# A change to a kernel

A Trainium2 kernel in Tile for eight cores. Each change is traced through the code before it is run; then its result is given, and at the end why.

## The inputs

From the reference program:

~~~python
kernel_name = 'mk_adaln_d2_jaxref_r8_e86b7f'
~~~

The reference program's inputs, by name, type and shape, before any split over the cores:

~~~text
L0_attn_x: bfloat16 [8, 1024, 128]
L0_attn_Wq: bfloat16 [512, 128]
L0_attn_Wk: bfloat16 [512, 128]
L0_attn_Wv: bfloat16 [1024, 128]
L0_ffn_w_q: bfloat16 [128, 2048]
L0_ffn_bn_gamma: bfloat16 [2048]
L0_ffn_bn_beta: bfloat16 [2048]
L0_ffn_keys: bfloat16 [8, 32, 2, 128]
L0_ffn_down_embed: bfloat16 [1024, 128]
L0_ffn_up_embed: bfloat16 [1024, 128]
L0_c: bfloat16 [8, 128]
L0_wmod: bfloat16 [128, 768]
L1_attn_W_qkva: bfloat16 [384, 128]
L1_attn_gamma: bfloat16 [128]
L1_ffn_W_r: bfloat16 [128, 128]
L1_ffn_W_k: bfloat16 [128, 128]
L1_ffn_W_v: bfloat16 [128, 128]
L1_ffn_mu_r: bfloat16 [128]
L1_ffn_mu_k: bfloat16 [128]
L1_c: bfloat16 [8, 128]
L1_wmod: bfloat16 [128, 768]
~~~

## The kernel

This version passes the check below.

~~~python
import concourse.bass as bass
import concourse.tile as tile
from concourse import mybir
from concourse.masks import make_identity
FT = mybir.ActivationFunctionType
OP = mybir.AluOpType
AX = mybir.AxisListType
ET = mybir.EngineType
f32 = mybir.dt.float32
bf16 = mybir.dt.bfloat16
f16 = mybir.dt.float16
i32 = mybir.dt.int32
PSUM = bass.MemoryType.PSUM
ALL = [list(range(8))]
LN_EXP = "natural_log_exp_and_others"
def input_shard_spec():
    core = ("core_a", "core_b", "hbm")
    return {
        "L0_attn_x": (core, None, None),
        "L0_c": (core, None),
        "L1_c": (core, None),
    }
def kernel(tc: tile.TileContext, ins: dict, outs: list) -> None:
    nc = tc.nc
    V, S, G, P = nc.vector, nc.scalar, nc.gpsimd, nc.tensor
    out = outs[0]
    with (
        tc.tile_pool(name="const", bufs=1) as cp,
        tc.tile_pool(name="work", bufs=2) as wp,
        tc.tile_pool(name="psA", bufs=2, space=PSUM) as psA,
        tc.tile_pool(name="psB", bufs=2, space=PSUM) as psB,
        tc.tile_pool(name="psC", bufs=2, space=PSUM) as psC,
    ):
        def T(shape, dt, name, tag=None):
            return cp.tile(shape, dt, name=name, tag=tag or name)
        def W(shape, dt, name, bufs=2):
            return wp.tile(shape, dt, name=name, bufs=bufs)
        def A(shape=(128, 1024), dt=f32):
            return psA.tile(list(shape), dt, name="pA")
        def B(shape=(128, 512), dt=f32):
            return psB.tile(list(shape), dt, name="pB")
        def C(shape=(128, 512), dt=f32):
            return psC.tile(list(shape), dt, name="pC")
        def load(name, shape, src, eng):
            t = T(shape, bf16, name)
            eng.dma_start(out=t[:], in_=src)
            return t
        def flat(ap):
            return ap.rearrange("p a b -> p (a b)")
        def mid(ap, shape):
            return ap.unsqueeze(1).to_broadcast(shape)
        sy, sc_, gp = nc.sync, nc.scalar, nc.gpsimd
        x = load("x", [128, 8, 128], ins["L0_attn_x"][0].rearrange("(c p u) d -> p c u d", p=128, u=2), sy)
        c0 = load("c0", [128, 1], ins["L0_c"].rearrange("a k -> k a"), sc_)
        wm0 = load("wm0", [128, 768], ins["L0_wmod"][:, :], sc_)
        wq = load("wq", [128, 4, 128], ins["L0_attn_Wq"].rearrange("(g p) d -> p g d", p=128), sy)
        wk = load("wk", [128, 4, 128], ins["L0_attn_Wk"].rearrange("(g p) d -> p g d", p=128), sy)
        wv = load("wv", [128, 8, 128], ins["L0_attn_Wv"].rearrange("(g p) d -> p g d", p=128), sc_)
        S.preload_act_table_set(LN_EXP)
        ident = T([128, 128], bf16, "ident")
        make_identity(nc, ident[:])
        fq = load("fq", [128, 2048], ins["L0_ffn_w_q"][:, :], sy)
        dn = load("dn", [128, 8, 128], ins["L0_ffn_down_embed"].rearrange("(c p) d -> p c d", p=128), sy)
        keys = load("keys", [32, 8, 2, 128], ins["L0_ffn_keys"].rearrange("h k s d -> k h s d"), sy)
        gam = load("gam", [128, 16], ins["L0_ffn_bn_gamma"].rearrange("(c p) -> p c", p=128), sy)
        bet = load("bet", [128, 16], ins["L0_ffn_bn_beta"].rearrange("(c p) -> p c", p=128), sy)
        iotx = T([128, 16, 32], i32, "iotx")
        G.iota(iotx[:], pattern=[[0, 16], [1, 32]], base=0, channel_multiplier=0)
        up = T([128, 32, 128], bf16, "up")
        for k in range(4):
            gp.dma_start(out=up[k * 32:(k + 1) * 32], in_=ins["L0_ffn_up_embed"].rearrange("(i j) d -> j i d", j=32))
        c1 = load("c1", [128, 1], ins["L1_c"].rearrange("a k -> k a"), sy)
        wm1 = load("wm1", [128, 768], ins["L1_wmod"][:, :], sy)
        wa = load("wa", [128, 3, 128], ins["L1_attn_W_qkva"].rearrange("(c p) d -> p c d", p=128), sy)
        gm1 = load("gm1", [128, 1], ins["L1_attn_gamma"].rearrange("(p a) -> p a", a=1), sy)
        wst = T([128, 3, 128], bf16, "wst")
        for k, n in enumerate(("L1_ffn_W_r", "L1_ffn_W_k", "L1_ffn_W_v")):
            sy.dma_start(out=wst[:, k, :], in_=ins[n][:, :])
        mur = load("mur", [128, 1], ins["L1_ffn_mu_r"].rearrange("(p a) -> p a", a=1), sy)
        muk = load("muk", [128, 1], ins["L1_ffn_mu_k"].rearrange("(p a) -> p a", a=1), sy)
        eps = T([128, 1], f32, "eps")
        V.memset(eps[:], 1e-5)
        one1 = T([128, 1], f32, "one1")
        V.memset(one1[:], 1.0)
        c43 = T([128, 1], f32, "c43")
        V.memset(c43[:], 43.0)
        def rsqrt(dst, v, n):
            y, a = W([128, n], f32, "rs_y"), W([128, n], f32, "rs_a")
            V.tensor_scalar(y[:].bitcast(i32), v.bitcast(i32), -0.5, float(0x5F3759DF), OP.mult, OP.add)
            for k in range(3):
                V.tensor_tensor(a[:], y[:], y[:], OP.mult)
                V.scalar_tensor_tensor(a[:], a[:], -0.5, v, OP.mult, OP.mult)
                V.scalar_tensor_tensor(dst if k == 2 else y[:], a[:], 1.5, y[:], OP.add, OP.mult)
        def ln_coef(src, t0, n):
            st, mv = W([128, n, 6], f32, "ln_st"), W([128, n, 2], f32, "ln_mv")
            rs, nb = W([128, n], f32, "ln_rs"), W([128, n], f32, "ln_nb")
            for t in range(n):
                V.bn_stats(st[:, t, :], src[:, t0 + t, :])
                V.bn_aggr(mv[:, t, :], st[:, t, :])
            S.activation(rs[:], mv[:, :, 1], FT.Ln, bias=eps[:])
            S.activation(rs[:], rs[:], FT.Exp, scale=-0.5)
            V.scalar_tensor_tensor(nb[:], mv[:, :, 0], -1.0, rs[:], OP.mult, OP.mult)
            return rs, nb
        def normalize(dst, src, t0, n, rs, nb, on_act):
            for t in range(n):
                if on_act(t):
                    S.activation(dst[:, t0 + t, :], src[:, t0 + t, :], FT.Identity, bias=nb[:, t:t + 1], scale=rs[:, t:t + 1])
                else:
                    V.tensor_scalar(dst[:, t0 + t, :], src[:, t0 + t, :], rs[:, t:t + 1], nb[:, t:t + 1], OP.mult, OP.add)
        def mod_columns(c, wm, name):
            cf, sg = W([128, 1], f32, "cf"), W([128, 1], f32, "sg")
            V.tensor_copy(cf[:], c[:])
            S.activation(sg[:], cf[:], FT.Exp, scale=-1.0)
            V.tensor_scalar(sg[:], sg[:], 1.0, None, OP.add)
            V.reciprocal(sg[:], sg[:])
            rep = T([128, 128], bf16, name + "r", "mrep")
            V.tensor_tensor(sg[:], sg[:], cf[:], OP.mult)
            V.tensor_copy(rep[:], sg[:].to_broadcast([128, 128]))
            pc, mc = B(), T([128, 6], f32, name + "c")
            for k in range(6):
                P.matmul(pc[:, k:k + 1], wm[:, k * 128:(k + 1) * 128], rep[:, 0:1], start=True, stop=True)
            V.tensor_copy(mc[:], pc[:, 0:6])
            V.tensor_scalar(mc[:, 1:5:3], mc[:, 1:5:3], 1.0, None, OP.add)
            clamp(mc[:, 2:6:3], 2)
            return rep, mc
        def clamp(g, n):
            lo, hi = W([128, 128], f32, "cl_lo"), W([128, 128], f32, "cl_hi")
            V.tensor_scalar(lo[:, :n], g, -0.25, None, OP.min)
            V.scalar_tensor_tensor(hi[:, :n], g, 0.25, lo[:, :n], OP.max, OP.subtract)
            V.scalar_tensor_tensor(hi[:, :n], g, 0.0, hi[:, :n], OP.is_ge, OP.mult)
            V.tensor_tensor(g, hi[:, :n], lo[:, :n], OP.add)
        def mod_rows(rep, wm, blocks, name):
            pb = B()
            for i, k in enumerate(blocks):
                P.matmul(pb[:, i * 128:(i + 1) * 128], rep[:], wm[:, k * 128:(k + 1) * 128], start=True, stop=True)
            n = len(blocks)
            mf, mb = T([128, n, 128], f32, name + "f", "mrowf"), T([128, n, 128], bf16, name + "b")
            V.tensor_copy(flat(mf[:]), pb[:, 0:n * 128])
            for i, k in enumerate(blocks):
                if k in (1, 4):
                    V.tensor_scalar(mf[:, i, :], mf[:, i, :], 1.0, None, OP.add)
                if k in (2, 5):
                    clamp(mf[:, i, :], 128)
            V.tensor_copy(flat(mb[:]), flat(mf[:]))
            return mb
        def fold(mc, k, name):
            L = T([128, 128], bf16, name)
            V.tensor_scalar(L[:], ident[:], mc[:, k:k + 1], None, OP.mult)
            V.tensor_scalar(L[0:1, :], L[0:1, :], mc[0:1, k:k + 1], None, OP.subtract)
            V.tensor_copy(L[:, 0:1], mc[:, k - 1:k])
            return L
        def vcopy(d, s):
            V.tensor_copy(d, s)
        def scopy(d, s):
            S.copy(d, s)
        def transpose4(pool, dst, src, t0, n, evac):
            pt = pool((128, 512), src.dtype)
            for t in range(n):
                P.transpose(pt[:, t * 128:(t + 1) * 128], src[:, t0 + t, :], ident[:])
            evac(flat(dst[:, t0:t0 + n, :]), pt[:, 0:n * 128])
        rep0, mc0 = mod_columns(c0, wm0, "m0")
        xh, h1T = T([128, 8, 128], bf16, "xh"), T([128, 8, 128], bf16, "h1T", "hs")
        wqT, wkT = T([128, 4, 128], bf16, "wqT", "rlu"), T([128, 4, 128], bf16, "wkT", "ka")
        transpose4(C, wqT, wq, 0, 4, scopy)
        transpose4(C, wkT, wk, 0, 4, scopy)
        for t0 in (0, 4):
            rs, nb = ln_coef(x, t0, 4)
            normalize(xh, x, t0, 4, rs, nb, lambda t: t % 2 == 1)
            transpose4(B, h1T, xh, t0, 4, lambda d, s: V.tensor_scalar(d, s, mc0[:, 1:2], mc0[:, 0:1], OP.mult, OP.add))
        V.memset(xh[:, :, 0:1], 1.0)
        h1f = flat(h1T[:])
        QT, KT = T([128, 4, 1024], bf16, "QT"), T([128, 4, 1024], bf16, "KT")
        def project(w, dst, g, q, evac, pool):
            pq = pool()
            P.matmul(pq[:], w[:, g, :], h1f[:, q * 512:(q + 1) * 512], start=True, stop=True)
            evac(dst[:, g, q * 512:(q + 1) * 512], pq[:])
        project(wkT, KT, 0, 0, vcopy, C)
        project(wqT, QT, 0, 0, scopy, C)
        project(wkT, KT, 0, 1, vcopy, C)
        La = fold(mc0, 1, "La")
        dga = T([128, 128], bf16, "dga")
        V.tensor_scalar(dga[:], ident[:], mc0[:, 2:3], None, OP.mult)
        tw = T([128, 8, 128], bf16, "tw", "xn")
        wvx = T([128, 8, 129], bf16, "wvx")
        V.memset(wvx[:, :, 128:129], 0.0)
        V.memset(wvx[0:1, :, 128:129], 1.0)
        def value_weights_a(h0):
            pw = B()
            for h in range(4):
                P.matmul(pw[:, h * 128:(h + 1) * 128], wv[:, h0 + h, :], dga[:], start=True, stop=True)
            V.tensor_copy(flat(tw[:, h0:h0 + 4, :]), pw[:])
        def value_weights_b(h0):
            pw = B()
            P.matmul(pw[:], La[:], flat(tw[:, h0:h0 + 4, :]), start=True, stop=True)
            V.tensor_copy(wvx[:, h0:h0 + 4, 0:128], pw[:].rearrange("p (a b) -> p a b", a=4))
        Lt = fold(mc0, 4, "Lt")
        fx, fxT = T([128, 2048], bf16, "fx"), T([128, 16, 128], bf16, "fxT")
        dnT, dnx = T([128, 8, 128], bf16, "dnT", "o1"), T([128, 1024], bf16, "dnx")
        kT = T([128, 16, 32], bf16, "kT")
        def prep_fx(k):
            pg = B()
            P.matmul(pg[:], Lt[:], fq[:, k * 512:(k + 1) * 512], start=True, stop=True)
            V.tensor_copy(fx[:, k * 512:(k + 1) * 512], pg[:])
        def prep_fxT(k0):
            pg = B()
            for k in range(4):
                P.matmul(pg[:, k * 128:(k + 1) * 128], fq[:, (k0 + k) * 128:(k0 + k + 1) * 128], Lt[:], start=True, stop=True)
            V.tensor_copy(flat(fxT[:, k0:k0 + 4, :]), pg[:])
        def prep_dnx(k):
            pg = B()
            P.matmul(pg[:], Lt[:], flat(dnT[:])[:, k * 512:(k + 1) * 512], start=True, stop=True)
            V.tensor_copy(dnx[:, k * 512:(k + 1) * 512], pg[:])
        def prep_kT(s):
            pk = B((128, 512), bf16)
            for h in range(8):
                P.transpose(pk[:, h * 32:(h + 1) * 32], keys[:, h, s, :], ident[0:32, 0:32])
            V.tensor_copy(kT[:, s * 8:(s + 1) * 8, :], pk[:, 0:256].rearrange("p (a b) -> p a b", a=8))
        late = {}
        def prep_up():
            mb = mod_rows(rep0, wm0, (5,), "m0")
            for k in range(4):
                V.tensor_tensor(up[:, k * 8:(k + 1) * 8, :], up[:, k * 8:(k + 1) * 8, :], mid(mb[:, 0, :], [128, 8, 128]), OP.mult)
        def prep_l1_cols():
            late["rep1"], late["mc1"] = mod_columns(c1, wm1, "m1")
        def prep_l1_rows():
            late["mb1"] = mod_rows(late["rep1"], wm1, (0, 1, 5), "m1")
        waT, wT = T([128, 3, 128], bf16, "waT"), T([128, 3, 128], bf16, "wT")
        wsc, wvg = T([128, 4, 128], bf16, "wsc"), T([128, 128], bf16, "wvg")
        def prep_wa():
            gs = T([128, 1], f32, "gs")
            V.tensor_scalar(gs[:], gm1[:], float(128 ** 0.5), None, OP.mult)
            transpose4(B, waT, wa, 0, 3, lambda d, s: V.tensor_scalar(d, s, gs[:], None, OP.mult))
        def prep_wT():
            transpose4(B, wT, wst, 0, 3, vcopy)
            mus = T([128, 4], f32, "mus")
            V.tensor_copy(mus[:, 0:1], mur[:])
            V.tensor_copy(mus[:, 2:3], muk[:])
            V.tensor_scalar(mus[:, 1:2], mur[:], -1.0, 1.0, OP.mult, OP.add)
            V.tensor_scalar(mus[:, 3:4], muk[:], -1.0, 1.0, OP.mult, OP.add)
            for k in range(4):
                V.tensor_scalar(wsc[:, k, :], wT[:, k // 2, :], mus[:, k:k + 1], None, OP.mult)
            V.tensor_tensor(wvg[:], wT[:, 2, :], late["mb1"][:, 2, :], OP.mult)
        iot = T([128, 32, 128], f16, "iot")
        def prep_iota(k):
            V.tensor_copy(iot[:, k * 8:(k + 1) * 8, :], iotx[:, 0, k * 8:(k + 1) * 8].unsqueeze(2).to_broadcast([128, 8, 128]))
        x2 = T([128, 8, 128], f32, "x2")
        xh2, xT = T([128, 8, 128], bf16, "xh2"), T([128, 8, 128], bf16, "xT")
        def ln2(t0, on_act):
            rs, nb = ln_coef(x2, t0, 4)
            normalize(xh2, x2, t0, 4, rs, nb, on_act)
            V.memset(xh2[:, t0:t0 + 4, 0:1], 1.0)
        def out_proj(ots, q, g, tp, r):
            py = B()
            y = py[:, 0:258].rearrange("p (a b) -> p a b", a=2)
            for k in range(2):
                t = tp * 2 + k
                P.matmul(y[:, k, :], ots[r][:, t * 128:(t + 1) * 128], wvx[:, 2 * g + r, :], start=True, stop=True)
            rl = W([128, 2], f32, "rl", 4)
            V.reciprocal(rl[:], y[:, :, 128])
            for k in range(2):
                t = q * 4 + tp * 2 + k
                base = x[:, t, :] if g == 0 and r == 0 else x2[:, t, :]
                V.scalar_tensor_tensor(x2[:, t, :], y[:, k, 0:128], rl[:, k:k + 1], base, OP.mult, OP.add)
        fill = [lambda: project(wkT, KT, 1, 0, vcopy, B), lambda: value_weights_a(0), lambda: value_weights_a(4),
                lambda: value_weights_b(0), lambda: project(wqT, QT, 1, 0, vcopy, B), lambda: project(wkT, KT, 1, 1, vcopy, B),
                lambda: value_weights_b(4),
                lambda: project(wkT, KT, 2, 0, vcopy, B), lambda: project(wqT, QT, 2, 0, vcopy, B), lambda: project(wkT, KT, 2, 1, vcopy, B),
                lambda: project(wkT, KT, 3, 0, vcopy, B), lambda: project(wqT, QT, 3, 0, vcopy, B), lambda: project(wkT, KT, 3, 1, vcopy, B)]
        fill += [lambda g=g: project(wqT, QT, g, 1, vcopy, B) for g in range(4)]
        fill += [lambda k=k: prep_fx(k) for k in range(4)] + [lambda k=k: prep_fxT(4 * k) for k in range(4)]
        fill += [lambda t=t: transpose4(B, dnT, dn, t, 4, vcopy) for t in (0, 4)] + [lambda k=k: prep_dnx(k) for k in range(2)]
        fill += [lambda s=s: prep_kT(s) for s in range(2)] + [prep_up, prep_l1_cols, prep_l1_rows, prep_wa, prep_wT]
        fill += [lambda k=k: prep_iota(k) for k in range(4)]
        units = [(q, g, kt) for q in range(2) for g in range(4) for kt in range(8)]
        scs = {}
        def scores(n):
            q, g, kt = units[n]
            sc = A()
            for r in range(2):
                P.matmul(sc[:, r * 512:(r + 1) * 512], KT[r * 64:(r + 1) * 64, g, kt * 128:(kt + 1) * 128],
                         QT[r * 64:(r + 1) * 64, g, q * 512:(q + 1) * 512], start=True, stop=True)
            scs[n] = sc
        proj = []
        with tc.manual_schedule(engines={ET.PE}):
            scores(0)
            scores(1)
            for n, (q, g, kt) in enumerate(units):
                if kt == 0:
                    acc = [C() for _ in range(2)]
                pe = W([128, 1024], bf16, "gt", 3)
                S.activation(pe[:], scs.pop(n)[:], FT.Exp)
                if n + 2 < len(units):
                    scores(n + 2)
                for r in range(2):
                    P.matmul(acc[r][:], xh[:, kt, :], pe[:, r * 512:(r + 1) * 512], start=kt == 0, stop=kt == 7)
                if kt % 2 == 1 and proj:
                    proj.pop(0)()
                elif fill:
                    fill.pop(0)()
                if kt == 7:
                    ot = W([128, 2, 512], bf16, "m")
                    ots = [ot[:, r, :] for r in range(2)]
                    for r in range(2):
                        (S.copy if n == 63 and r == 1 else V.tensor_copy)(ots[r], acc[r][:])
                    proj += [lambda ots=ots, q=q, g=g, tp=tp, r=r: out_proj(ots, q, g, tp, r) for tp in range(2) for r in range(2)]
                    if (q, g) == (0, 3):
                        proj.append(lambda: ln2(0, lambda t: False))
                        proj.append(lambda: transpose4(B, xT, xh2, 0, 4, vcopy))
            while fill:
                fill.pop(0)()
            while proj:
                proj.pop(0)()
        ln2(4, lambda t: t % 2 == 1)
        pC = C()
        for t in range(8):
            P.matmul(pC[:, 0:128], xh2[:, t, :], xh2[:, t, :], start=t == 0, stop=t == 7)
        Cs = T([128, 128], bf16, "Cs")
        V.tensor_scalar(Cs[:], pC[:, 0:128], 1.0 / 8192, None, OP.mult)
        transpose4(C, xT, xh2, 4, 4, scopy)
        mine = T([128, 32], f32, "mine")
        for k0 in range(0, 16, 4):
            pg = B()
            for k in range(4):
                P.matmul(pg[:, k * 128:(k + 1) * 128], fx[:, (k0 + k) * 128:(k0 + k + 1) * 128], Cs[:], start=True, stop=True)
            for k in range(4):
                j = W([128, 128], bf16, "junk")
                V.scalar_tensor_tensor(j[:], pg[:, k * 128:(k + 1) * 128], 1.0, fxT[:, k0 + k, :], OP.mult, OP.mult,
                                       accum_out=mine[:, 16 + k0 + k:17 + k0 + k])
            S.copy(mine[:, k0:k0 + 4], pg[:].rearrange("p (a b) -> p a b", a=4)[:, :, 0])
        every = T([128, 8, 32], f32, "every")
        with tc.collective(replica_groups=ALL, shared_outs=[every[:]], sems=1) as cc:
            (recv,) = cc.sems
            inc = cc.remote_dma_broadcast_einops(every[:], mine[:], remote_sem=recv, repeat="R p f -> S p R f")
            cc.wait_inc(recv, inc, acquire=[every[:]])
        xq = xT[:].rearrange("p t (q s) -> p q t s", q=4)
        ga = T([128, 8, 32, 32], bf16, "ga")
        def gelu(i0):
            pa = A()
            for i in range(4):
                for q in range(4):
                    P.matmul(pa[q * 32:(q + 1) * 32, i * 256:(i + 1) * 256], dnx[:, (i0 + i) * 32:(i0 + i + 1) * 32], xq[:, q],
                             start=True, stop=True, tile_position=(0, q * 32))
            S.activation(ga[:, :, i0:i0 + 4, :].rearrange("p t i s -> p i t s"), pa[:].rearrange("p (i t s) -> p i t s", i=4, t=8), FT.Gelu_apprx_tanh)
        for k in range(3):
            gelu(4 * k)
        tot = T([128, 32], f32, "tot")
        V.tensor_reduce(tot[:], every[:].rearrange("p r f -> p f r"), AX.X, OP.add)
        var = T([128, 16], f32, "var")
        V.tensor_tensor(var[:], tot[:, 0:16], tot[:, 0:16], OP.mult)
        V.tensor_tensor(var[:], tot[:, 16:32], var[:], OP.subtract)
        V.tensor_scalar(var[:], var[:], 0.0, 1e-5, OP.max, OP.add)
        sc16, bi16 = T([128, 16], f32, "sc16"), T([128, 16], f32, "bi16")
        rsqrt(sc16[:], var[:], 16)
        V.tensor_tensor(sc16[:], sc16[:], gam[:], OP.mult)
        k2 = T([128, 16, 32], bf16, "k2")
        V.tensor_tensor(k2[:], kT[:], sc16[:].unsqueeze(2).to_broadcast([128, 16, 32]), OP.mult)
        V.tensor_tensor(bi16[:], tot[:, 0:16], sc16[:], OP.mult)
        zb = T([128, 16, 128], bf16, "zb")
        G.memset(zb[:], 0.0)
        V.tensor_tensor(zb[:, :, 0], bet[:], bi16[:], OP.subtract)
        pwe = C()
        for k in range(16):
            P.matmul(pwe[:, k * 32:(k + 1) * 32], fxT[:, k, :], k2[:, k, :], start=True, stop=False)
            P.matmul(pwe[:, k * 32:(k + 1) * 32], zb[:, k, :], kT[:, k, :], start=False, stop=True)
        we = T([128, 512], bf16, "we")
        V.tensor_copy(we[:], pwe[:])
        x3 = T([128, 8, 128], f32, "x3")
        identh = T([128, 128], f16, "identh")
        V.tensor_copy(identh[:], ident[:])
        sel, RO = {}, {}
        def select(c):
            X8, Y8 = W([128, 16, 8], f32, "X8"), W([128, 16, 8], f32, "Y8")
            for u in range(2):
                psim = C()
                P.matmul(psim[:], xT[:, 2 * c + u, :], we[:], start=True, stop=True)
                sx = W([128, 16, 32], i32, "sx")
                V.scalar_tensor_tensor(sx[:], psim[:].bitcast(i32).rearrange("p (a b) -> p a b", a=16), -32, iotx[:], OP.bitwise_and, OP.bitwise_or)
                for h in range(8):
                    V.max(X8[:, u * 8 + h, :], sx[:, h, :].bitcast(f32))
                for h in range(8):
                    V.max(Y8[:, u * 8 + h, :], sx[:, 8 + h, :].bitcast(f32))
            xi, yi = W([128, 16, 8], i32, "xi"), W([128, 16, 8], i32, "yi")
            V.tensor_scalar(xi[:], X8[:].bitcast(i32), 31, 5, OP.bitwise_and, OP.logical_shift_left)
            V.tensor_scalar(yi[:], Y8[:].bitcast(i32), 31, None, OP.bitwise_and)
            cand, cidx = W([128, 16, 20], f32, "cand"), W([128, 16, 20], i32, "cidx")
            for E, o, a, b, op in ((V, cand, X8, Y8, OP.add), (V, cidx, xi, yi, OP.bitwise_or)):
                E.tensor_tensor(o[:, :, 0:8], a[:, :, 0:1].to_broadcast([128, 16, 8]), b[:], op)
                E.tensor_tensor(o[:, :, 8:12], a[:, :, 1:2].to_broadcast([128, 16, 4]), b[:, :, 0:4], op)
                E.tensor_tensor(o[:, :, 12:16].rearrange("p h (a b) -> p h a b", a=2), a[:, :, 2:4].unsqueeze(3).to_broadcast([128, 16, 2, 2]),
                                b[:, :, 0:2].unsqueeze(2).to_broadcast([128, 16, 2, 2]), op)
                E.tensor_tensor(o[:, :, 16:20], a[:, :, 4:8], b[:, :, 0:1].to_broadcast([128, 16, 4]), op)
            V.scalar_tensor_tensor(cand[:].bitcast(i32), cand[:].bitcast(i32), -1024, cidx[:], OP.bitwise_and, OP.bitwise_or)
            best = W([128, 16, 8], f32, "best")
            for h in range(16):
                V.max(best[:, h, :], cand[:, h, :])
            d8, z = W([128, 16, 8], f32, "d8"), W([128, 16], f32, "z")
            V.tensor_tensor(d8[:], best[:], best[:, :, 0:1].to_broadcast([128, 16, 8]), OP.subtract)
            S.activation(d8[:], d8[:], FT.Exp)
            V.tensor_reduce(z[:], d8[:], AX.X, OP.add)
            V.reciprocal(z[:], z[:])
            pack = W([128, 3, 128], f16, "pack")
            V.tensor_tensor(pack[:, 0, :].rearrange("p (h k) -> p h k", k=8), d8[:], z[:].unsqueeze(2).to_broadcast([128, 16, 8]), OP.mult)
            ib = W([128, 2, 128], i32, "ib")
            bi = flat(best[:]).bitcast(i32)
            V.tensor_scalar(ib[:, 0, :], bi, 5, 31, OP.logical_shift_right, OP.bitwise_and)
            V.tensor_scalar(ib[:, 1, :], bi, 31, None, OP.bitwise_and)
            V.tensor_copy(pack[:, 1:3, :], ib[:])
            ppk = C((128, 512), f16)
            for k in range(3):
                P.transpose(ppk[:, k * 128:(k + 1) * 128], pack[:, k, :], identh[:])
            pkT = W([128, 3, 128], f16, "pkT")
            S.copy(flat(pkT[:]), ppk[:, 0:384])
            sel[c] = pkT
        def build(c):
            pkT = sel.pop(c)
            O = T([128, 32, 128], f16, "O%d" % c, ("QT", "KT")[c % 2])
            sh = [128, 32, 128]
            V.tensor_tensor(O[:], iot[:], mid(pkT[:, 1, :], sh), OP.is_equal)
            R2 = W([128, 32, 128], f16, "R2", 2)
            for k in range(0, 32, 8):
                R = W([128, 8, 128], f16, "R")
                V.tensor_tensor(R[:], iot[:, k:k + 8, :], mid(pkT[:, 2, :], [128, 8, 128]), OP.is_equal)
                V.tensor_tensor(R2[:, k:k + 8, :], R[:], mid(pkT[:, 0, :], [128, 8, 128]), OP.mult)
            RO[c] = (R2, O)
        def tokens(c):
            R, O = RO.pop(c)
            pgs = [A((128, 32, 32)) for _ in range(2)]
            for s_ in range(32):
                for q in range(4):
                    for u in range(2):
                        tk = q * 32 + s_
                        P.matmul(pgs[u][q * 32:(q + 1) * 32, s_, :], R[u * 64:(u + 1) * 64, :, tk], O[u * 64:(u + 1) * 64, :, tk],
                                 start=True, stop=True, tile_position=(u * 64, q * 32))
            return pgs
        def mix(c, pgs):
            py = B()
            for u in range(2):
                t = 2 * c + u
                gt, m = W([128, 32, 32], bf16, "gt", 3), W([128, 32, 32], bf16, "m")
                S.copy(gt[:], pgs[u][:].rearrange("p s i -> p i s"))
                V.tensor_tensor(m[:], gt[:], ga[:, t], OP.mult)
                for i in range(32):
                    for q in range(4):
                        P.matmul(py[q * 32:(q + 1) * 32, u * 128:(u + 1) * 128], m[q * 32:(q + 1) * 32, i, :], up[q * 32:(q + 1) * 32, i, :],
                                 start=i == 0, stop=i == 31, tile_position=(q * 32, q * 32))
            V.tensor_tensor(flat(x3[:, 2 * c:2 * c + 2, :]), py[:, 0:256], flat(x2[:, 2 * c:2 * c + 2, :]), OP.add)
        mc1, mb1 = late["mc1"], late["mb1"]
        x4 = T([128, 8, 128], f32, "x4", "fq")
        xh4, xnT = T([128, 8, 128], bf16, "xh4", "xh2b"), T([128, 4, 128, 2], bf16, "xnT")
        ys, o1 = T([128, 4, 256], f32, "ys", "fx"), T([128, 4, 128, 2], bf16, "o1")
        hs = T([128, 1025], bf16, "hs")
        V.memset(hs[:, 0:1], 0.0)
        ob = T([128, 8, 128], bf16, "ob", "xh")
        def sigmoid(dst, src, n):
            e = W([128, n], f32, "sg_e")
            S.activation(e[:], src, FT.Relu, bias=c43[:])
            S.activation(e[:], e[:], FT.Exp, scale=-1.0, bias=c43[:])
            S.activation(e[:], e[:], FT.Ln, bias=one1[:])
            S.activation(dst, e[:], FT.Exp, scale=-1.0)
        def layer1(c):
            t0 = 2 * c
            rs, nb = ln_coef(x3, t0, 2)
            xh3, h3 = W([128, 2, 128], f16, "xh3"), W([128, 2, 128], f16, "h3")
            for t in range(2):
                S.activation(xh3[:, t, :], x3[:, t0 + t, :], FT.Identity, bias=nb[:, t:t + 1], scale=rs[:, t:t + 1])
            V.tensor_tensor(h3[:], xh3[:], mid(mb1[:, 1, :], [128, 2, 128]), OP.mult)
            V.tensor_tensor(h3[:], h3[:], mid(mb1[:, 0, :], [128, 2, 128]), OP.add)
            nn, sq = W([128, 2], f32, "nn"), W([128, 2, 128], f16, "sq")
            for t in range(2):
                S.activation(sq[:, t, :], h3[:, t, :], FT.Square, accum_out=nn[:, t:t + 1])
            V.tensor_scalar(nn[:], nn[:], 1e-24, None, OP.max)
            S.activation(nn[:], nn[:], FT.Ln)
            S.activation(nn[:], nn[:], FT.Exp, scale=-0.5)
            xn = W([128, 2, 128], bf16, "xnb")
            for t in range(2):
                V.tensor_scalar(xn[:, t, :], h3[:, t, :], nn[:, t:t + 1], None, OP.mult)
            pt = B((128, 512), bf16)
            for t in range(2):
                P.transpose(pt[:, t * 128:(t + 1) * 128], xn[:, t, :], ident[:])
            S.copy(xnT[:, c].rearrange("p a u -> p u a"), pt[:, 0:256].rearrange("p (u a) -> p u a", u=2))
            xc = flat(xnT[:, c])
            pa, pq = B(), C()
            P.matmul(pa[:, 0:256], waT[:, 2, :], xc, start=True, stop=True)
            P.matmul(pa[:, 256:512], waT[:, 1, :], xc, start=True, stop=True)
            P.matmul(pq[:, 0:256], waT[:, 0, :], xc, start=True, stop=True)
            sa = W([128, 256], f32, "sa")
            sigmoid(sa[:], pa[:, 0:256], 256)
            V.tensor_tensor_scan(ys[:, c, :], sa[:], pa[:, 256:512], 0.0 if c == 0 else ys[:, c - 1, 255:256], OP.mult, OP.add)
            V.scalar_tensor_tensor(flat(o1[:, c]), pq[:, 0:256], mc1[:, 2:3], ys[:, c, :], OP.mult, OP.mult)
            pt = B((128, 512), bf16)
            for t in range(2):
                P.transpose(pt[:, t * 128:(t + 1) * 128], o1[:, c, :, t], ident[:])
            V.tensor_tensor(flat(x4[:, t0:t0 + 2, :]), pt[:, 0:256], flat(x3[:, t0:t0 + 2, :]), OP.add)
            rs, nb = ln_coef(x4, t0, 2)
            for t in range(2):
                S.activation(xh4[:, t0 + t, :], x4[:, t0 + t, :], FT.Identity, bias=nb[:, t:t + 1], scale=rs[:, t:t + 1])
            pt = B((128, 512), bf16)
            for t in range(2):
                P.transpose(pt[:, t * 128:(t + 1) * 128], xh4[:, t0 + t, :], ident[:])
            o = 1 + c * 256
            S.activation(hs[:, o:o + 256].rearrange("p (a u) -> p u a", u=2), pt[:, 0:256].rearrange("p (u a) -> p u a", u=2), FT.Identity,
                         bias=mc1[:, 3:4], scale=mc1[:, 4:5])
            now, prev = hs[:, o:o + 256], hs[:, o - 1:o + 255]
            pk, prv = C(), B()
            P.matmul(pk[:, 0:256], wsc[:, 2, :], now, start=True, stop=False)
            P.matmul(pk[:, 0:256], wsc[:, 3, :], prev, start=False, stop=True)
            rl, ka = W([128, 256], bf16, "relu"), W([128, 128, 2], bf16, "ka2")
            S.activation(rl[:], pk[:, 0:256], FT.Relu)
            V.tensor_tensor(flat(ka[:]), rl[:], rl[:], OP.mult)
            for t in range(2):
                P.matmul(prv[:, t * 128:(t + 1) * 128], now.rearrange("p (a u) -> p a u", u=2)[:, :, t], wsc[:, 0, :], start=True, stop=False)
                P.matmul(prv[:, t * 128:(t + 1) * 128], prev.rearrange("p (a u) -> p a u", u=2)[:, :, t], wsc[:, 1, :], start=False, stop=True)
                P.matmul(prv[:, 256 + t * 128:384 + t * 128], ka[:, :, t], wvg[:], start=True, stop=True)
            sr = W([128, 256], f32, "sr")
            sigmoid(sr[:], prv[:, 0:256], 256)
            V.tensor_tensor(sr[:], prv[:, 256:512], sr[:], OP.mult)
            oc = flat(ob[:, t0:t0 + 2, :])
            V.tensor_tensor(oc, sr[:], flat(x4[:, t0:t0 + 2, :]), OP.add)
            allo = T([128, 8, 256], bf16, "allo%d" % c, ("fxT", "zb", "keys", "allo3")[c])
            with tc.collective(replica_groups=ALL, shared_outs=[allo[:]], sems=1) as cc:
                (rcv,) = cc.sems
                inc = cc.remote_dma_broadcast_einops(allo[:], oc, remote_sem=rcv, repeat="R p f -> S p R f")
                cc.wait_inc(rcv, inc, acquire=[allo[:]])
            dst = out.rearrange("r (c p u) d -> c p r (u d)", p=128, u=2)[c]
            sy.dma_start(out=dst[:, 0:4], in_=allo[:, 0:4, :])
            sc_.dma_start(out=dst[:, 4:8], in_=allo[:, 4:8, :])
        select(0)
        build(0)
        for k in range(3, 8):
            gelu(4 * k)
        S.preload_act_table_set(LN_EXP)
        for c in range(4):
            pgs = tokens(c)
            if c < 3:
                select(c + 1)
            mix(c, pgs)
            if c < 3:
                build(c + 1)
            layer1(c)
~~~

## The check

Each version is built for the chip and then run in the instruction-level simulator with its race detector on. The run must end, and the outputs must be finite and agree with the reference within bounds. A version can fail by a data race, a semaphore race, a deadlock, NaN or inf, wrong values, a read of memory that it has not written, or a refusal by the build. The simulator fills memory that was never written with NaN and refuses most reads of bytes that still belong to an earlier tile. Tile gives a tile its slot at its first write; tiles of one tag take their slots in the order in which the code first writes them, while other ready work may be reordered; a deadlock over slots is found when the kernel is built. The race detector takes semaphore waits and drains, with what follows from them, as order. Queue order serves between TensorE's matmuls and transposes, except in the row-tile case below; on another engine it does not order a compute instruction's write after an earlier compute instruction's read, whatever the distance. It also counts as data races, when nothing orders them, two engines on one PSUM bank and 32-partition quadrant, reads included; two matmuls from different row tiles of one tiling mode into one bank and quadrant; and two Pool instructions in which different Q7 cores both read or both write the same 16 partitions, the cores being counted from each operand's start partition. A wait on an engine's compute instruction covers its earlier compute instructions. Most reads of SBUF or PSUM bytes last written under another tensor's name are refused, padding included.

## Change 1, to the kernel above

~~~diff
--- before.py
+++ after.py
@@ -91,14 +91,19 @@
                 V.tensor_tensor(a[:], y[:], y[:], OP.mult)
                 V.scalar_tensor_tensor(a[:], a[:], -0.5, v, OP.mult, OP.mult)
                 V.scalar_tensor_tensor(dst if k == 2 else y[:], a[:], 1.5, y[:], OP.add, OP.mult)
-        def ln_coef(src, t0, n):
+        def ln_coef(src, t0, n, on_act=True):
             st, mv = W([128, n, 6], f32, "ln_st"), W([128, n, 2], f32, "ln_mv")
             rs, nb = W([128, n], f32, "ln_rs"), W([128, n], f32, "ln_nb")
             for t in range(n):
                 V.bn_stats(st[:, t, :], src[:, t0 + t, :])
                 V.bn_aggr(mv[:, t, :], st[:, t, :])
-            S.activation(rs[:], mv[:, :, 1], FT.Ln, bias=eps[:])
-            S.activation(rs[:], rs[:], FT.Exp, scale=-0.5)
+            if on_act:
+                S.activation(rs[:], mv[:, :, 1], FT.Ln, bias=eps[:])
+                S.activation(rs[:], rs[:], FT.Exp, scale=-0.5)
+            else:
+                ve = W([128, n], f32, "ln_ve")
+                V.tensor_scalar(ve[:], mv[:, :, 1], 1e-5, None, OP.add)
+                rsqrt(rs[:], ve[:], n)
             V.scalar_tensor_tensor(nb[:], mv[:, :, 0], -1.0, rs[:], OP.mult, OP.mult)
             return rs, nb
         def normalize(dst, src, t0, n, rs, nb, on_act):
@@ -158,6 +163,11 @@
             for t in range(n):
                 P.transpose(pt[:, t * 128:(t + 1) * 128], src[:, t0 + t, :], ident[:])
             evac(flat(dst[:, t0:t0 + n, :]), pt[:, 0:n * 128])
+        def product(dst, terms, evac):
+            pa = B()
+            for o, l, m in terms:
+                P.matmul(pa[:, o:o + m.shape[-1]], l, m, start=True, stop=True)
+            evac(dst, pa[:])
         rep0, mc0 = mod_columns(c0, wm0, "m0")
         xh, h1T = T([128, 8, 128], bf16, "xh"), T([128, 8, 128], bf16, "h1T", "hs")
         wqT, wkT = T([128, 4, 128], bf16, "wqT", "rlu"), T([128, 4, 128], bf16, "wkT", "ka")
@@ -184,32 +194,22 @@
         wvx = T([128, 8, 129], bf16, "wvx")
         V.memset(wvx[:, :, 128:129], 0.0)
         V.memset(wvx[0:1, :, 128:129], 1.0)
+        def project2(w, dst, g, q):
+            product(dst[:, g, q * 512:(q + 1) * 512], [(0, w[:, g, :], h1f[:, q * 512:(q + 1) * 512])], vcopy)
         def value_weights_a(h0):
-            pw = B()
-            for h in range(4):
-                P.matmul(pw[:, h * 128:(h + 1) * 128], wv[:, h0 + h, :], dga[:], start=True, stop=True)
-            V.tensor_copy(flat(tw[:, h0:h0 + 4, :]), pw[:])
+            product(flat(tw[:, h0:h0 + 4, :]), [(h * 128, wv[:, h0 + h, :], dga[:]) for h in range(4)], vcopy)
         def value_weights_b(h0):
-            pw = B()
-            P.matmul(pw[:], La[:], flat(tw[:, h0:h0 + 4, :]), start=True, stop=True)
-            V.tensor_copy(wvx[:, h0:h0 + 4, 0:128], pw[:].rearrange("p (a b) -> p a b", a=4))
+            product(wvx[:, h0:h0 + 4, 0:128], [(0, La[:], flat(tw[:, h0:h0 + 4, :]))], lambda d, p: vcopy(d, p.rearrange("p (a b) -> p a b", a=4)))
         Lt = fold(mc0, 4, "Lt")
         fx, fxT = T([128, 2048], bf16, "fx"), T([128, 16, 128], bf16, "fxT")
         dnT, dnx = T([128, 8, 128], bf16, "dnT", "o1"), T([128, 1024], bf16, "dnx")
         kT = T([128, 16, 32], bf16, "kT")
         def prep_fx(k):
-            pg = B()
-            P.matmul(pg[:], Lt[:], fq[:, k * 512:(k + 1) * 512], start=True, stop=True)
-            V.tensor_copy(fx[:, k * 512:(k + 1) * 512], pg[:])
+            product(fx[:, k * 512:(k + 1) * 512], [(0, Lt[:], fq[:, k * 512:(k + 1) * 512])], scopy)
         def prep_fxT(k0):
-            pg = B()
-            for k in range(4):
-                P.matmul(pg[:, k * 128:(k + 1) * 128], fq[:, (k0 + k) * 128:(k0 + k + 1) * 128], Lt[:], start=True, stop=True)
-            V.tensor_copy(flat(fxT[:, k0:k0 + 4, :]), pg[:])
+            product(flat(fxT[:, k0:k0 + 4, :]), [(k * 128, fq[:, (k0 + k) * 128:(k0 + k + 1) * 128], Lt[:]) for k in range(4)], scopy)
         def prep_dnx(k):
-            pg = B()
-            P.matmul(pg[:], Lt[:], flat(dnT[:])[:, k * 512:(k + 1) * 512], start=True, stop=True)
-            V.tensor_copy(dnx[:, k * 512:(k + 1) * 512], pg[:])
+            product(dnx[:, k * 512:(k + 1) * 512], [(0, Lt[:], flat(dnT[:])[:, k * 512:(k + 1) * 512])], scopy)
         def prep_kT(s):
             pk = B((128, 512), bf16)
             for h in range(8):
@@ -245,78 +245,100 @@
             V.tensor_copy(iot[:, k * 8:(k + 1) * 8, :], iotx[:, 0, k * 8:(k + 1) * 8].unsqueeze(2).to_broadcast([128, 8, 128]))
         x2 = T([128, 8, 128], f32, "x2")
         xh2, xT = T([128, 8, 128], bf16, "xh2"), T([128, 8, 128], bf16, "xT")
-        def ln2(t0, on_act):
-            rs, nb = ln_coef(x2, t0, 4)
-            normalize(xh2, x2, t0, 4, rs, nb, on_act)
-            V.memset(xh2[:, t0:t0 + 4, 0:1], 1.0)
-        def out_proj(ots, q, g, tp, r):
+        def ln2(c, last):
+            rs, nb = ln_coef(x2, 2 * c, 2, last)
+            if last:
+                normalize(xh2, x2, 2 * c, 2, rs, nb, lambda t: t == 1)
+            else:
+                for t in range(2):
+                    G.tensor_scalar(xh2[:, 2 * c + t, :], x2[:, 2 * c + t, :], rs[:, t:t + 1], nb[:, t:t + 1], OP.mult, OP.add)
+            V.memset(xh2[:, 2 * c:2 * c + 2, 0:1], 1.0)
+        def out_proj(ot, c, g, r):
             py = B()
-            y = py[:, 0:258].rearrange("p (a b) -> p a b", a=2)
             for k in range(2):
-                t = tp * 2 + k
-                P.matmul(y[:, k, :], ots[r][:, t * 128:(t + 1) * 128], wvx[:, 2 * g + r, :], start=True, stop=True)
+                P.matmul(py[:, k * 129:k * 129 + 129], ot[:, r, k * 128:(k + 1) * 128], wvx[:, 2 * g + r, :], start=True, stop=True)
             rl = W([128, 2], f32, "rl", 4)
-            V.reciprocal(rl[:], y[:, :, 128])
-            for k in range(2):
-                t = q * 4 + tp * 2 + k
-                base = x[:, t, :] if g == 0 and r == 0 else x2[:, t, :]
-                V.scalar_tensor_tensor(x2[:, t, :], y[:, k, 0:128], rl[:, k:k + 1], base, OP.mult, OP.add)
-        fill = [lambda: project(wkT, KT, 1, 0, vcopy, B), lambda: value_weights_a(0), lambda: value_weights_a(4),
-                lambda: value_weights_b(0), lambda: project(wqT, QT, 1, 0, vcopy, B), lambda: project(wkT, KT, 1, 1, vcopy, B),
-                lambda: value_weights_b(4),
-                lambda: project(wkT, KT, 2, 0, vcopy, B), lambda: project(wqT, QT, 2, 0, vcopy, B), lambda: project(wkT, KT, 2, 1, vcopy, B),
-                lambda: project(wkT, KT, 3, 0, vcopy, B), lambda: project(wqT, QT, 3, 0, vcopy, B), lambda: project(wkT, KT, 3, 1, vcopy, B)]
-        fill += [lambda g=g: project(wqT, QT, g, 1, vcopy, B) for g in range(4)]
-        fill += [lambda k=k: prep_fx(k) for k in range(4)] + [lambda k=k: prep_fxT(4 * k) for k in range(4)]
-        fill += [lambda t=t: transpose4(B, dnT, dn, t, 4, vcopy) for t in (0, 4)] + [lambda k=k: prep_dnx(k) for k in range(2)]
-        fill += [lambda s=s: prep_kT(s) for s in range(2)] + [prep_up, prep_l1_cols, prep_l1_rows, prep_wa, prep_wT]
-        fill += [lambda k=k: prep_iota(k) for k in range(4)]
-        units = [(q, g, kt) for q in range(2) for g in range(4) for kt in range(8)]
+            V.reciprocal(rl[:], py[:, 128:258:129])
+            y, ts = W([128, 2, 128], f32, "y"), slice(2 * c, 2 * c + 2)
+            V.tensor_tensor(y[:], py[:, 0:258].rearrange("p (a b) -> p a b", a=2)[:, :, 0:128], rl[:].unsqueeze(2).to_broadcast([128, 2, 128]), OP.mult)
+            base = x if g == 0 and r == 0 else x2
+            (V if (c, g) == (3, 3) else G).tensor_tensor(x2[:, ts, :], y[:], base[:, ts, :], OP.add)
+        def pj(w, d, g, q):
+            return lambda: project2(w, d, g, q)
+        fill = {0: [pj(wkT, KT, 1, 1), lambda: value_weights_a(0)], 2: [pj(wkT, KT, 2, 0), lambda: value_weights_b(0)],
+                3: [pj(wkT, KT, 2, 1), pj(wqT, QT, 3, 0)], 6: [pj(wkT, KT, 3, 0), pj(wkT, KT, 3, 1)],
+                7: [lambda: value_weights_a(4), pj(wqT, QT, 0, 1)], 8: [lambda: value_weights_b(4), pj(wqT, QT, 1, 1)],
+                10: [pj(wqT, QT, 2, 1), pj(wqT, QT, 3, 1)]}
+        units = [(c, g, j) for c in range(4) for g in range(4) for j in range(4)]
         scs = {}
         def scores(n):
-            q, g, kt = units[n]
-            sc = A()
-            for r in range(2):
-                P.matmul(sc[:, r * 512:(r + 1) * 512], KT[r * 64:(r + 1) * 64, g, kt * 128:(kt + 1) * 128],
-                         QT[r * 64:(r + 1) * 64, g, q * 512:(q + 1) * 512], start=True, stop=True)
+            c, g, j = units[n]
+            sc = A((128, 2, 2, 256))
+            for k in range(2):
+                for r in range(2):
+                    h, o = slice(r * 64, r * 64 + 64), (2 * j + k) * 128
+                    P.matmul(sc[:, r, k, :], KT[h, g, o:o + 128], QT[h, g, c * 256:(c + 1) * 256], start=True, stop=True)
             scs[n] = sc
         proj = []
         with tc.manual_schedule(engines={ET.PE}):
+            for t in (0, 4):
+                transpose4(B, dnT, dn, t, 4, scopy)
+            for k in range(2):
+                prep_kT(k)
+            project(wkT, KT, 1, 0, vcopy, C)
+            project(wqT, QT, 1, 0, scopy, C)
+            project(wqT, QT, 2, 0, vcopy, C)
             scores(0)
             scores(1)
-            for n, (q, g, kt) in enumerate(units):
-                if kt == 0:
+            for n, (c, g, j) in enumerate(units):
+                if j == 0:
                     acc = [C() for _ in range(2)]
-                pe = W([128, 1024], bf16, "gt", 3)
-                S.activation(pe[:], scs.pop(n)[:], FT.Exp)
+                pe = W([128, 2, 2, 256], bf16, "gt", 3)
+                S.activation(pe[:].rearrange("p a b c -> p (a b c)"), scs.pop(n)[:].rearrange("p a b c -> p (a b c)"), FT.Exp)
                 if n + 2 < len(units):
                     scores(n + 2)
-                for r in range(2):
-                    P.matmul(acc[r][:], xh[:, kt, :], pe[:, r * 512:(r + 1) * 512], start=kt == 0, stop=kt == 7)
-                if kt % 2 == 1 and proj:
-                    proj.pop(0)()
-                elif fill:
-                    fill.pop(0)()
-                if kt == 7:
-                    ot = W([128, 2, 512], bf16, "m")
-                    ots = [ot[:, r, :] for r in range(2)]
-                    for r in range(2):
-                        (S.copy if n == 63 and r == 1 else V.tensor_copy)(ots[r], acc[r][:])
-                    proj += [lambda ots=ots, q=q, g=g, tp=tp, r=r: out_proj(ots, q, g, tp, r) for tp in range(2) for r in range(2)]
-                    if (q, g) == (0, 3):
-                        proj.append(lambda: ln2(0, lambda t: False))
-                        proj.append(lambda: transpose4(B, xT, xh2, 0, 4, vcopy))
-            while fill:
-                fill.pop(0)()
+                if j == 1:
+                    while proj:
+                        proj.pop(0)()
+                for f in fill.pop(n, ()):
+                    f()
+                for k in range(2):
+                    for h in range(2):
+                        hs_ = slice(h * 64, h * 64 + 64)
+                        P.matmul(acc[h][:].rearrange("p (a b) -> p a b", a=2), xh[hs_, 2 * j + k, :], pe[hs_, :, k, :],
+                                 start=j == 0 and k == 0, stop=j == 3 and k == 1)
+                if j == 3:
+                    ot = W([128, 2, 256], bf16, "m")
+                    o0 = W([128, 512], f32, "two")
+                    V.tensor_copy(o0[:], acc[0][:])
+                    V.tensor_tensor(flat(ot[:]), o0[:], acc[1][:], OP.add)
+                    proj += [lambda ot=ot, c=c, g=g, r=r: out_proj(ot, c, g, r) for r in range(2)]
+                    if g == 3 and c < 3:
+                        proj.append(lambda c=c: ln2(c, False))
+                    if g == 0 and c > 0:
+                        proj.append(lambda c=c: transpose4(B, xT, xh2, 2 * c - 2, 2, vcopy))
+            for k in range(4):
+                prep_fx(k)
             while proj:
                 proj.pop(0)()
-        ln2(4, lambda t: t % 2 == 1)
+            for k in range(4):
+                prep_fxT(4 * k)
+            for k in range(2):
+                prep_dnx(k)
+            prep_up()
+            prep_l1_cols()
+            prep_l1_rows()
+            prep_wa()
+            prep_wT()
+            for k in range(4):
+                prep_iota(k)
+        ln2(3, True)
         pC = C()
         for t in range(8):
             P.matmul(pC[:, 0:128], xh2[:, t, :], xh2[:, t, :], start=t == 0, stop=t == 7)
         Cs = T([128, 128], bf16, "Cs")
         V.tensor_scalar(Cs[:], pC[:, 0:128], 1.0 / 8192, None, OP.mult)
-        transpose4(C, xT, xh2, 4, 4, scopy)
+        transpose4(C, xT, xh2, 6, 2, scopy)
         mine = T([128, 32], f32, "mine")
         for k0 in range(0, 16, 4):
             pg = B()
@@ -340,9 +362,9 @@
                 for q in range(4):
                     P.matmul(pa[q * 32:(q + 1) * 32, i * 256:(i + 1) * 256], dnx[:, (i0 + i) * 32:(i0 + i + 1) * 32], xq[:, q],
                              start=True, stop=True, tile_position=(0, q * 32))
-            S.activation(ga[:, :, i0:i0 + 4, :].rearrange("p t i s -> p i t s"), pa[:].rearrange("p (i t s) -> p i t s", i=4, t=8), FT.Gelu_apprx_tanh)
-        for k in range(3):
-            gelu(4 * k)
+            return S.activation(ga[:, :, i0:i0 + 4, :].rearrange("p t i s -> p i t s"), pa[:].rearrange("p (i t s) -> p i t s", i=4, t=8), FT.Gelu_apprx_tanh)
+        for k in range(8):
+            last = gelu(4 * k)
         tot = T([128, 32], f32, "tot")
         V.tensor_reduce(tot[:], every[:].rearrange("p r f -> p f r"), AX.X, OP.add)
         var = T([128, 16], f32, "var")
@@ -395,7 +417,13 @@
                 V.max(best[:, h, :], cand[:, h, :])
             d8, z = W([128, 16, 8], f32, "d8"), W([128, 16], f32, "z")
             V.tensor_tensor(d8[:], best[:], best[:, :, 0:1].to_broadcast([128, 16, 8]), OP.subtract)
-            S.activation(d8[:], d8[:], FT.Exp)
+            if c == 0:
+                with tc.issue_after(last.ins):
+                    pre = S.preload_act_table_set(LN_EXP)
+                with tc.issue_after(pre.ins):
+                    S.activation(d8[:], d8[:], FT.Exp)
+            else:
+                S.activation(d8[:], d8[:], FT.Exp)
             V.tensor_reduce(z[:], d8[:], AX.X, OP.add)
             V.reciprocal(z[:], z[:])
             pack = W([128, 3, 128], f16, "pack")
@@ -526,9 +554,6 @@
             sc_.dma_start(out=dst[:, 4:8], in_=allo[:, 4:8, :])
         select(0)
         build(0)
-        for k in range(3, 8):
-            gelu(4 * k)
-        S.preload_act_table_set(LN_EXP)
         for c in range(4):
             pgs = tokens(c)
             if c < 3:
~~~

### Trace

**Step 1. Hunks in order.**
- `ln_coef` gains `on_act`; the False branch adds the work tile `ln_ve` and calls `rsqrt`.
- `product` is new: one `B()` tile, a list of matmuls, one evacuation.
- `project2`, `value_weights_*` and `prep_fx/fxT/dnx` go through `product`; the prep ones now evacuate on ScalarE.
- `ln2` works on chunks of two tiles, with Pool doing the scaling when not last. `out_proj` uses a new tile `y` and adds on Pool.
- `fill` becomes a dict; `units` becomes (c, g, j), 4×4×4.
- `scores` writes an `A` tile (128,2,2,256). The value matmul is split into two 64-row halves, one per accumulator, joined through a new tile `two`.
- The prep work moves before or after the loop.
- All eight `gelu` calls move ahead of the statistics. The table preload moves into `select(0)` under `tc.issue_after`.

**Step 2. `product`.** `evac(dst, pa[:])` reads all 512 columns. Are all of them written? `value_weights_a` gives offsets 0, 128, 256, 384 with `dga` 128 wide. `prep_fxT` gives the same offsets with `Lt`. The other callers give one term of 512. Every column is written. The rearranged copy into `wvx[:, h0:h0 + 4, 0:128]` is 4×128 on both sides.

**Step 3. Scores banks.** The tile has 1024 fp32, or 4 KiB, two banks. `sc[:, r, k, :]` starts at byte 2048r+1024k, so r selects the bank. The row tile is also r (`KT[h, …]` with h at 64r). Do two row tiles ever meet in one bank? Row tile 0 goes to bank 0 and row tile 64 to bank 1, for both k. Two `start=True` matmuls share a bank at disjoint columns and neither accumulates further, so clearing the bits loses no data. PSUM use is 4+2+2 banks, the full eight.

**Step 4. Accumulators.** `acc[h]` takes `xh[hs_, 2*j+k, :]` and `pe[hs_, :, k, :]`, K=64, output [128,2,256], one whole bank. h=0 and h=1 use different `C()` tiles, so different banks. Each h sees start at j=0,k=0 and stop at j=3,k=1: eight matmuls, one `first_mm` in its bank. The next group reuses the slots only after `V.tensor_copy(o0[:], acc[0][:])` and the add have read them; that wait also orders old and new row tiles. Numerically, `acc[0]` holds tokens 0–63 of each key tile, `acc[1]` the rest; their sum is the full contraction, with r as the outer column index. `V.tensor_tensor(flat(ot[:]), o0[:], acc[1][:], OP.add)` has only one PSUM input, as the Trainium skill's PSUM page requires for VectorE.

**Step 5. Are Q and K written before they are read?** n = 16c+4g+j, and `scores(n + 2)` comes before that trip's fill.
- n=0 calls scores(2): K g0 second half, projected before the block.
- n=2 calls scores(4): g1; K(1,0) and Q(1,0) come before the loop.
- n=4 calls scores(6): K(1,1), from fill 0.
- n=6 calls scores(8): K(2,0), fill 2; Q(2,0) before the loop.
- n=8 calls scores(10): K(2,1), fill 3.
- n=10 calls scores(12): K(3,0), fill 6; Q(3,0), fill 3.
- n=12 calls scores(14): K(3,1), fill 6.
- n=30 calls scores(32), c=2, columns 512 on: Q(·,1), fills 7, 8 and 10.
- n=61 calls scores(63), the last.
No read precedes its write.

**Step 6. Value weights.** The first `out_proj` runs at n=5 and reads `wvx[:, 0]` and `[:, 1]`; `value_weights_b(0)` ran at fill 2, after a(0) at fill 0. g=2 runs at n=13; a(4) is at 7, b(4) at 8. All written in time.

**Step 7. `out_proj`.** `py` columns 0–128 and 129–257 are written. `py[:, 128:258:129]` gives 128 and 257, the two sums. The token slice 2c..2c+1 matches Q columns 256c onward. Is Pool legal here? `G.tensor_tensor` reads `y`, `x` or `x2`, all SBUF; only VectorE reads `py`. The GPSIMD page warns that consecutive Pool instructions are no barrier between cores; every operand here starts at partition 0 with 128 partitions, so each core keeps its own 16, and Tile puts waits on the dependencies.

**Step 8. `ln2`.** For c=0 it runs at n=17, after both g=3 `out_proj` calls in the same list. `rsqrt(rs[:], ve[:], 2)` writes `rs` at k=2, from `y` and `a` written just above. Pool then writes `xh2`, and `V.memset` on column 0 follows as a tracked overwrite. Transposes with `2 * c - 2` for c=1,2,3 fill `xT` tiles 0–5; `transpose4(C, xT, xh2, 6, 2, scopy)` fills 6–7. Statistics read all eight `xh2` tiles after `ln2(3, True)`. The final `while proj` drains c=3, g=3 before it.

**Step 9. Can slots deadlock?** `ot` has two slots; the previous one's readers run at the next j=1, before the next write. `y` is freed by the Pool add, which needs no later matmul. Each `B` tile is evacuated by V or S without waiting on later PE work. `gt` with three slots is freed by matmuls already in PE order. No cycle appears.

**Step 10. Space.** New: `y` 2×1024 bytes, `two` 2×2048, `ln_ve` 2×32: 6,208 bytes. The const pool sums to about 131.5 KB and work to about 67.2 KB, so about 204.9 KB with the growth, against about 208 KiB. The roughly 8 KB left is enough. `ot` shrinks inside tag `m`, whose maximum stays 2048; `pe` keeps 2048 in `gt`.

**Step 11. Gelu and the preload.** All eight `gelu` calls need full `xT` and `dnx`: the former is complete by Step 8, the latter by `prep_dnx`. `select(0)` reads `last`, bound by the loop at outer level; the parameter `last` of `ln2` is local to it. The edges run gelu → preload → Exp on ScalarE; no gelu depends on `select`, so no cycle forms. Whether `preload_act_table_set` returns an object with `.ins` is not shown on the printed lines; nothing printed contradicts it.

**Step 12. Moved preps.** `prep_wT` reads `late["mb1"]`, set by `prep_l1_rows` two calls earlier. `prep_l1_rows` reads `late["rep1"]` from `prep_l1_cols`. `dnT` is fully transposed before the loop and last read in `prep_dnx`, ahead of `o1` reusing its tag. `O0` takes the `QT` tag after all scores.

**Step 13. Weighing.** No fault was established. The riskiest new access is the pair of 64-row value matmuls; separate `acc[h]` banks close it, with the VectorE reads ordering reuse. The residual doubt is the builder's handling of `pre.ins` and the new Pool instructions. The forecast is that the check is passed.

Verdict before the run: it passes the check (chance of passing: 82 in 100).

### Result

The version passed the check.

## Why change 1 passed

A near version read memory that it had not written, or went out of bounds:

~~~text
concourse.bass_interp.WorkerFailure: Worker process crashed during simulation: 1 (exit code 1), 2 (exit code 1), 3 (exit code 1), 4 (exit code 1), 5 (exit code 1), 6 (exit code 1), 7 (exit code 1), 8 (exit code 1)
Worker 1 raised RuntimeError: Attempt to read data for sbuf tensor QT_258 (id: 48) accessed memory that's uninitialized
(The other workers' errors are in this exception's `raised`, and on stderr.)
~~~

From that version to this one (the hunks that bear on the fault; 6 others are left out):

~~~diff
--- before.py
+++ after.py
@@ -260,14 +260,14 @@
             rl = W([128, 2], f32, "rl", 4)
             V.reciprocal(rl[:], py[:, 128:258:129])
-            for k in range(2):
-                t = 2 * c + k
-                base = x[:, t, :] if g == 0 and r == 0 else x2[:, t, :]
-                V.scalar_tensor_tensor(x2[:, t, :], py[:, k * 129:k * 129 + 128], rl[:, k:k + 1], base, OP.mult, OP.add)
-        fill = [lambda: project2(wkT, KT, 1, 0), lambda: project2(wqT, QT, 1, 0), lambda: project2(wkT, KT, 1, 1),
-                lambda: value_weights_a(0), lambda: value_weights_b(0), lambda: value_weights_a(4), lambda: value_weights_b(4)]
-        fill += [lambda g=g, w=w, d=d, q=q: project2(w, d, g, q) for g in (2, 3) for w, d, q in ((wkT, KT, 0), (wqT, QT, 0), (wkT, KT, 1))]
-        fill += [lambda g=g: project2(wqT, QT, g, 1) for g in range(4)]
-        fill += [lambda k=k: prep_dnx(k) for k in range(2)]
-        fill += [lambda k=k: prep_fx(k) for k in range(4)] + [lambda k=k: prep_fxT(4 * k) for k in range(4)]
+            y, ts = W([128, 2, 128], f32, "y"), slice(2 * c, 2 * c + 2)
+            V.tensor_tensor(y[:], py[:, 0:258].rearrange("p (a b) -> p a b", a=2)[:, :, 0:128], rl[:].unsqueeze(2).to_broadcast([128, 2, 128]), OP.mult)
+            base = x if g == 0 and r == 0 else x2
+            (V if (c, g) == (3, 3) else G).tensor_tensor(x2[:, ts, :], y[:], base[:, ts, :], OP.add)
+        def pj(w, d, g, q):
+            return lambda: project2(w, d, g, q)
+        fill = {0: [pj(wkT, KT, 1, 1), lambda: value_weights_a(0)], 2: [pj(wkT, KT, 2, 0), lambda: value_weights_b(0)],
+                3: [pj(wkT, KT, 2, 1), pj(wqT, QT, 3, 0)], 6: [pj(wkT, KT, 3, 0), pj(wkT, KT, 3, 1)],
+                7: [lambda: value_weights_a(4), pj(wqT, QT, 0, 1)], 8: [lambda: value_weights_b(4), pj(wqT, QT, 1, 1)],
+                10: [pj(wqT, QT, 2, 1), pj(wqT, QT, 3, 1)]}
         units = [(c, g, j) for c in range(4) for g in range(4) for j in range(4)]
         scs = {}
@@ -286,4 +286,7 @@
             for k in range(2):
                 prep_kT(k)
+            project(wkT, KT, 1, 0, vcopy, C)
+            project(wqT, QT, 1, 0, scopy, C)
+            project(wqT, QT, 2, 0, vcopy, C)
             scores(0)
             scores(1)
@@ -298,6 +301,6 @@
                     while proj:
                         proj.pop(0)()
-                elif fill:
-                    fill.pop(0)()
+                for f in fill.pop(n, ()):
+                    f()
                 for k in range(2):
                     for h in range(2):
~~~

The easiest place to break was the point where g=1 is first needed. On trip n, `scores(n + 2)` comes before that trip's fill. So n=2 runs `scores(4)`, unit (0, 1, 0), which reads `KT` and `QT` for g=1, columns from 0.

The near version popped `fill` in `elif fill:`, so not at j == 1. Trip n=0 popped `project2(wkT, KT, 1, 0)` and n=1 popped none. Trip n=2 would pop `project2(wqT, QT, 1, 0)` only after `scores(4)` had been issued. The code places that read first, and a write that comes later in the code is made to wait for the read, so the matmul read `QT` columns that nothing had written. That fits the message's "sbuf tensor QT_258 … uninitialized"; the message does not name the read, but `scores(0)` to `scores(3)` read only g=0, so `scores(4)` is the first to meet unwritten `QT` columns.

This version issues `project(wkT, KT, 1, 0, vcopy, C)` and `project(wqT, QT, 1, 0, scopy, C)`, with Q for g=2, before `scores(0)`. The keyed dict supplies the rest ahead of need: Q's second halves at 7, 8 and 10 for n=30 on, K(1,1) at 0 for n=4, K(2,0) at 2 for n=6, K(2,1) and Q(3,0) at 3 for n=8 and n=10, K(3,0) and K(3,1) at 6 for n=10 and n=12.

The rule, that most reads of unwritten bytes are refused, comes from the check's text and the message.

The trace in hindsight. The forecast was right. Step 5 decided it: it put `scores(n + 2)` before the fill and matched the projections it lists to the trips that read them, which is the order the near version broke. Recounted, its trips hold, as do the eight matmuls of Step 4, the 6,208 bytes of Step 10 and its pool sums. No step that bears on the verdict is false. Step 1 is loose in two places: only five of the eight `gelu` calls moved, and they stand ahead of the reduction into `tot` but behind the local sums in `mine`; and the add in `out_proj` stays on VectorE for (c, g) == (3, 3). Step 13 ranked the 64-row value matmuls as riskiest, while the near version's failure lay in the order that Step 5 had closed. Step 11 left `pre.ins` open as not printed, and Step 13 left the new Pool instructions in doubt; the pass settles for the build and the simulator that both are accepted, and nothing about the chip.

To carry over. When producers are spread as fillers through a software-pipelined loop under a fixed engine order, find the trip that issues each prefetched read, and check that its producer is placed before that read within the trip, not merely in the same trip.
